# A change to a kernel

A Trainium2 kernel in Tile. Each change is traced through the code before it is run; then its result is given, and at the end why.

## The inputs

From the reference program:

~~~python
kernel_name = 'mk_xattn_ffn_d1_seqx_r4_3b9cda'
~~~

The reference program's inputs, by name, type and shape:

~~~text
x: float32 [8, 256, 512]
ctx_2048: float32 [8, 256, 512]
mask_Bx1x2048_fk1: float32 [8, 1, 512]
L0_xattn_Wq: float32 [256, 256]
L0_xattn_bq: float32 [256]
L0_xattn_Wk: float32 [256, 256]
L0_xattn_bk: float32 [256]
L0_xattn_Wv: float32 [256, 256]
L0_xattn_bv: float32 [256]
L0_ffn_router_w: float32 [8, 512]
L0_ffn_shared_gate: float32 [352, 512]
L0_ffn_shared_up: float32 [352, 512]
L0_ffn_shared_down: float32 [512, 352]
L0_ffn_w_gate: float32 [8, 352, 512]
L0_ffn_w_up: float32 [8, 352, 512]
L0_ffn_w_down: float32 [8, 512, 352]
~~~

## The kernel

This version passes the check below. Parts that the changes do not touch are left out, as marked.

~~~python
from collections import deque
from contextlib import ExitStack
import concourse.bass as bass
import concourse.tile as tile
from concourse import mybir
from concourse.masks import make_identity, make_upper_triangular
from concourse._compat import with_exitstack
F32 = mybir.dt.float32
BF16 = mybir.dt.bfloat16
I32 = mybir.dt.int32
AF = mybir.ActivationFunctionType
ALU = mybir.AluOpType
AX = mybir.AxisListType
PSUM = bass.MemoryType.PSUM
P = 128
B, C, T = 8, 256, 512
HEADS, HD = 16, 16
E, I = 8, 352
NKC = T // P
ICH = [(0, 128), (128, 128), (256, 96)]
ECH = [(0, 128), (128, 128), (I - 128, 128)]
BIG = 1.0e6
EPS = 1e-5
NG = 4
NSTEP = 4
NB = B - 1
ROWS = 2 * NB * P
NT = 2 * 2 * NB + E - 1
# ... lines 29 to 46 left out
    w_up: bass.AP,
    w_down: bass.AP,
    out: bass.AP,
):
    nc = tc.nc
    ctx.enter_context(tc.manual_schedule())
    def pool(name, bufs, **kw):
        return ctx.enter_context(tc.tile_pool(name=name, bufs=bufs, **kw))
    const = pool("const", 1)
    wts = pool("wts", 1)
    one = pool("one", 1)
# ... lines 58 to 68 stand in the diff
        if turn[0]:
            nc.vector.tensor_copy(dst, ps)
        else:
            nc.scalar.copy(dst, ps)
    S = {}
    def load_batch(b, queues=None):
        q1, q2 = queues or (nc.sync, nc.sync)
        xt = two.tile([P, 2, T], F32, tag="x", name=f"x{b}")
        q1.dma_start(out=xt, in_=x[b].rearrange("(h p) t -> p h t", p=P))
        mb = one.tile([P, T], F32, tag="mb", name=f"mb{b}")
        q2.dma_start(out=mb, in_=mask[b, 0].partition_broadcast(P))
        ct = one.tile([P, 2, T], F32, tag="ctx", name=f"ctx{b}")
# ... lines 81 to 87 stand in the diff
    load_batch(0, (nc.sync, nc.scalar))
    wk_nat, wv_nat = load_square(Wk), load_square(Wv)
    ident = const.tile([P, P], F32, name="ident")
# ... lines 91 to 97 stand in the diff
        for a in range(2):
            row = NG * side + 2 * a
            nc.scalar.dma_start(out=bnat[row : row + 2, :, a, :], in_=by_group[a])
    alpha = const.tile([P, 2, 2, NG // 2], F32, name="alpha")
    beta = const.tile([P, 2, 2], F32, name="beta")
    mine = const.tile([P, 2], F32, name="mine")
    pt = ps_m.tile([P, 2, 2, NG // 2], F32, tag="mm", name="pt")
    nc.tensor.transpose(
        pt.rearrange("p s a c -> p (s a c)"), bnat.rearrange("r j a d -> r (j a d)"), ident[: 2 * NG, : 2 * NG]
    )
    nc.vector.tensor_scalar(alpha[:, 0], pt[:, 0], 0.25, None, ALU.mult)
    nc.vector.tensor_copy(alpha[:, 1], pt[:, 1])
    for a in range(2):
        r = HD * (1 - a)
        R0, R1, R2 = (rowis[:, r + i : r + i + 1] for i in range(3))
        nc.vector.tensor_reduce(mine[:, a : a + 1], rowis[:, HD * a : HD * a + HD], AX.X, ALU.add)
        nc.vector.tensor_scalar(beta[:, 0, a : a + 1], R0, -BIG, None, ALU.mult)
        nc.vector.tensor_add(beta[:, 1, a : a + 1], R0, R1)
        for R, big in ((R1, -BIG), (R0, BIG)):
            nc.vector.scalar_tensor_tensor(
                alpha[:, 0, a], R.to_broadcast([P, 2]), big, alpha[:, 0, a], ALU.mult, ALU.add
# ... lines 119 to 128 left out
    before = const.tile([P, P], BF16, name="before")
    make_upper_triangular(nc, before, 1.0, diag=False)
# ... lines 131 to 133 left out
    upto = const.tile([P, E, E], F32, name="upto")
    nc.gpsimd.memset(upto, 0.0)
    for e in range(E):
        nc.gpsimd.memset(base0[:, e : e + 1], float(ROWS * e))
        nc.gpsimd.memset(upto[:, e, : e + 1], 1.0)
    tv = const.tile([P, NT], F32, name="tv")
    nc.gpsimd.iota(tv, [[1, NT]], channel_multiplier=0, allow_small_or_imprecise_dtypes=True)
    HIT = const.tile([P, NB, 2, 2, E], F32, name="HIT")
    POS = const.tile([P, NB, 2, 2], F32, name="POS")
    WT = const.tile([P, NB, 2, 2], F32, name="WT")
    HZ = []
    for i in range(2):
        HZ.append(const.tile([P, I], BF16, name=f"hz{i}"))
    bvb = const.tile([P, C], F32, name="bvb")
    NM = []
    for i in range(2):
        nm = const.tile([P, NSTEP, P], F32, name=f"nm{i}")
        nc.gpsimd.memset(nm, 0.0)
        NM.append(nm)
    xs = dram.tile([E * ROWS, T], BF16, name="xs")
    gu16 = dram.tile([E, 2, I, T], BF16, name="gu16")
    d16 = dram.tile([E, T, I], BF16, name="d16")
    ys = dram.tile([NT * P, T], F32, name="ys")
    ACC = [[dram.tile([P, T], F32, name=f"accd{b}_{tt}") for tt in range(2)] for b in range(NB)]
    WqT = wts.tile([P, 2, 2, 4, 2, HD], F32, name="WqT")
    WkT = wts.tile([P, 2, 2, 4, 2, HD], F32, name="WkT")
    WvT = wts.tile([P, 2, C], F32, name="WvT")
    def turn_square(nat):
        pt = ps_m.tile([P, 2, 2, P], F32, tag="mm", name="pt")
        for kc in range(2):
            for oh in range(2):
                nc.tensor.transpose(pt[:, kc, oh, :], nat[:, oh, kc * P : (kc + 1) * P], ident)
        return pt.rearrange("p k o c -> p k (o c)")
    guT = wts.tile([P, E, 2, NKC, I], BF16, name="guT")
    dT = wts.tile([P, E, 3, T], BF16, name="dT")
# ... lines 169 to 175 stand in the diff
            nc.tensor.transpose(pt[:, kc, :], nat[:, kc * P : (kc + 1) * P], ident[:E, :E])
        nc.vector.tensor_copy(sguT[:, 1, :, I:], pt)
# ... lines 178 to 184 stand in the diff
                for kc in range(NKC):
                    nc.tensor.transpose(pt[:, kc, :n], nat[:n, kc * P : (kc + 1) * P], ident[:n, :n])
# ... lines 187 to 193 stand in the diff
                for ic, (i0, n) in enumerate(ICH):
                    nc.tensor.transpose(pt[:n, ic, :], nat[:, i0 : i0 + n], ident)
                cols = slice(hc * P, (hc + 1) * P)
                evacuate(dst[:, 0:2, cols], pt[:, 0:2, :])
                evacuate(dst[: ICH[2][1], 2, cols], pt[: ICH[2][1], 2, :])
            return go
        def of(gate, up, down, gu, d):
            for m, W in ((0, gate), (1, up)):
                for ic in range(3):
                    yield lambda W=W, m=m, ic=ic: up_rows(W, gu[:, m], ic)
            for hc in range(NKC):
                yield lambda hc=hc: down_rows(down, d, hc)
        todo = list(of(shared_gate, shared_up, shared_down, sguT, sdT))
        ahead = deque()
        def one_more():
            while todo and len(ahead) < 3:
                ahead.append(todo.pop(0)())
            ahead.popleft()()
        return [(0.5, one_more)] * len(todo)
    def expert_weights():
# ... lines 214 to 217 left out
        def turned(e, i):
            if i < 2:
                nc.sync.dma_start_transpose(out=guT[:, e, i], in_=gu16[e, i])
            else:
                nc.sync.dma_start_transpose(out=dT[:, e, 0:2], in_=d16[e, :, : 2 * P])
                nc.sync.dma_start_transpose(out=dT[:, e, 2], in_=d16[e, :, I - P :])
                nc.gpsimd.memset(dT[: 3 * P - I, e, 2], 0.0)
        return [[lambda e=e, i=i, f=f: f(e, i) for e in range(E) for i in range(3)] for f in (cast, turned)]
    def norm_stats(row):
        mv = four.tile([P, 2], F32, tag="mv", name="mv")
        st = two.tile([P, 6], F32, tag="st", name="st")
        nc.vector.bn_stats(st, row)
        nc.vector.bn_aggr(mv, st)
        ve = two.tile([P, 1], F32, tag="ve", name="ve")
        nc.vector.tensor_scalar(ve, mv[:, 1:2], EPS, None, ALU.add)
        rs = four.tile([P, 1], F32, tag="rs", name="rs")
        nc.gpsimd.tensor_tensor(rs, ve, mhalf, ALU.pow)
        return mv, rs
    def mask_context(b):
        s = S[b]
        for i in range(2):
            nc.gpsimd.tensor_mul(s["ctx"][:, i, :], s["ctx"][:, i, :], s["mb"])
    def start_stats(b, i):
        s = S[b]
        s["stats", i] = norm_stats(s["x"][:, i, :])
    def start_norm(b, engine):
        s = S[b]
# ... lines 245 to 251 stand in the diff
        if only in (None, 0):
            V = two.tile([P, 4, HEADS // 2, 3, HD], F32, tag="V", name=f"V{b}")
            nc.gpsimd.memset(V[:, :, :, 1, :].rearrange("p s h d -> p (s h) d"), 1.0)
            S[b]["V"] = V
        V = S[b]["V"]
        ct = S[b]["ctx"]
        by_pair = lambda t: t.rearrange("p (h o d) -> p o h d", o=2, d=HD)
        for sc in range(4) if only is None else [only]:
            ps = ps_m.tile([P, C], F32, tag="mm", name="psv")
            for kc in range(2):
                nc.tensor.matmul(
                    ps, ct[:, kc, sc * P : (sc + 1) * P], WvT[:, kc, :], start=(kc == 0), stop=(kc == 1)
                )
            for odd in range(2):
                nc.vector.scalar_tensor_tensor(
                    V[:, sc, :, 2 * odd, :],
                    by_pair(bvb)[:, odd], mcol[:, b * 4 + sc : b * 4 + sc + 1], by_pair(ps)[:, odd],
                    ALU.mult, ALU.add,
                )
    QK = {}
    EXTRA = {}
    def extra_rows(G, side, engine):
        b, g = divmod(G, NG)
        if True:
            for a in range(2):
                t = three.tile([P, T], F32, tag="extra", name=f"extra{side}_{G + a}")
                engine.tensor_scalar(
                    t, S[b]["mb"], alpha[:, side, a, g // 2 : g // 2 + 1], beta[:, side, a : a + 1],
                    ALU.mult, ALU.add,
                )
                EXTRA[G + a, side] = t
    def project_qk(G, side):
        b, g = divmod(G, NG)
        W, rhs = ((WqT, S[b]["xm"]), (WkT, S[b]["ctx"]))[side]
        ps = ps_m.tile([P, T], F32, tag="mm", name="psk" if side else "psq")
        for kc in range(2):
            nc.tensor.matmul(
                ps, W[:, kc, g // 2].rearrange("p j a d -> p (j a d)"), rhs[:, kc, :],
                start=(kc == 0), stop=(kc == 1),
            )
        for a in range(2):
            t = four.tile([P, T], F32, tag="qk"[side], name=f"{'qk'[side]}{G + a}")
            nc.vector.scalar_tensor_tensor(
                t, ps, mine[:, a : a + 1], EXTRA.pop((G + a, side)), ALU.mult, ALU.add
            )
            QK.setdefault(G + a, []).append(t)
    def row_max(G, tci, half, tag="s1"):
        q, k = QK[G]
        ps = ps_s.tile([P, 2, T], F32, tag=tag, name=tag)
        for jj in range(2):
            r = slice(32 * (2 * half + jj), 32 * (2 * half + jj) + 32)
            nc.tensor.matmul(ps[:, jj, :], q[r, tci * P : (tci + 1) * P], k[r, :], start=True, stop=True)
        c0 = 64 * half + HD * (1 - G % 2) + 2
        nc.vector.reduce_max(NM[G % 2][:, tci, c0 : c0 + 33 : 32], ps, axis=AX.X)
    def take_max(G):
        q, _ = QK[G]
        ps = ps_m.tile([P, T], F32, tag="mm", name="psn")
        for tci in range(NSTEP):
# ... lines 310 to 312 left out
    def exp_scores(G, sc, half):
        q, k = QK[G]
        if (G, sc) not in ET:
            ET[G, sc] = {}
        ps = ps_s.tile([P, 2, T], F32, tag="s2", name="s2")
        for jj in range(2):
            r = slice(32 * (2 * half + jj), 32 * (2 * half + jj) + 32)
            nc.tensor.matmul(ps[:, jj, :], k[r, sc * P : (sc + 1) * P], q[r, :], start=True, stop=True)
        e = three.tile([P, 2, T], F32, tag="e", name="e")
        nc.scalar.activation(e, ps, AF.Exp)
        ET[G, sc][half] = e
    AVT = {}
    def attend(G, sc):
        b, g = divmod(G, NG)
        V = S[b]["V"]
        if sc == 0:
            AVT[G] = ps_av.tile([P, T], F32, tag="av", name="av")
        et = ET.pop((G, sc))
        for j in (2, 3, 0, 1):
            nc.tensor.matmul(
                AVT[G][32 * j : 32 * j + 32, :],
                V[:, sc, 2 * g + j // 2, j % 2 : j % 2 + 2, :].rearrange("p o d -> p (o d)"),
                et[j // 2][:, j % 2, :],
                start=(sc == 0),
                stop=(sc == NSTEP - 1),
            )
    UT = {}
    def divide_copy(G):
        u = one.tile([P, T], F32, tag="u", name=f"u{G}")
        nc.scalar.copy(u, AVT.pop(G))
        UT[G] = u
    OT = {}
    def divide(G):
        b, g = divmod(G, NG)
        u = UT.pop(G)
        ps = ps_m.tile([P, NSTEP, P], F32, tag="mm", name="psd")
        for tci in range(NSTEP):
            nc.tensor.transpose(ps[:, tci, :], u[:, tci * P : (tci + 1) * P], ident)
        if g % 2 == 0:
            OT[b, g // 2] = one.tile([P, NSTEP, 2, 4, HD], F32, tag="O", name=f"O{G}")
        blocks = ps.rearrange("p c (h k d) -> p (c h) k d", k=4, d=HD)
        rd = two.tile([P, 2 * NSTEP, 2, 1], F32, tag="rd16", name="rd")
        nc.vector.reciprocal(rd[:, :, :, 0], blocks[:, :, 1:3, 0])
        m = mcol[:, 4 * b : 4 * b + 4].rearrange("p (c o) -> p c o", o=1)
        by_c = rd.rearrange("p (c h) o x -> p c (h o x)", h=2)
        nc.vector.tensor_mul(by_c, by_c, m.to_broadcast([P, NSTEP, 4]))
        for o in range(2):
            nc.vector.tensor_mul(
                OT[b, g // 2][:, :, g % 2, o::2, :],
                ps.rearrange("p c (h k d) -> p c h k d", k=4, d=HD)[:, :, :, 3 * o, :],
                rd.rearrange("p (c h) o x -> p c h o x", h=2)[:, :, :, o, :].to_broadcast([P, NSTEP, 2, HD]),
            )
    def residual(b, tt):
        s = S[b]
        ps = ps_m.tile([P, T], F32, tag="mm", name="psx")
# ... lines 368 to 374 stand in the diff
        S[b]["tstats", tt] = norm_stats(S[b]["acc", tt])
    def token_norm(b, tt):
        s = S[b]
# ... lines 378 to 384 stand in the diff
    def late(tag):
        if tag not in LATE:
            LATE[tag] = one.tile([P, 4, T], BF16, tag=tag, name="late_" + tag)
        return LATE[tag]
    def turn_tokens(b, tt):
# ... lines 390 to 396 stand in the diff
        for kc in range(NKC):
            nc.tensor.transpose(ps[:, kc, :], xn[:, kc * P : (kc + 1) * P], ident)
        cols = slice(tt * P, (tt + 1) * P)
        nc.scalar.copy(s["xT"][:, :, cols], ps)
        if b >= NB:
            nc.gpsimd.tensor_copy(s["xTb"][:, :, cols], s["xT"][:, :, cols])
        else:
            s["xnb", tt] = two.tile([P, T], BF16, tag="xnb", name="xnb")
            nc.gpsimd.tensor_copy(s["xnb", tt], xn)
    def route(b):
        sm = lambda nm, n=E: one.tile([P, 2, n], F32, tag="r_" + nm, name=nm)
# ... lines 408 to 410 left out
        def logits():
            ps = ps_m.tile([P, 2, E], F32, tag="mm", name="psr")
            for tt in range(2):
                nc.tensor.transpose(ps[:, tt, :], S[b]["logT"][:, tt * P : (tt + 1) * P], ident[:E, :E])
# ... lines 415 to 421 left out
        def weights():
# ... lines 423 to 426 left out
        def pick(i):
            left = t["w"] if i == 0 else t["left"]
            best = sm("best", 1)
            t[i] = hit = HIT[:, b, i] if b < NB else sm(f"hit{i}")
# ... lines 431 to 433 left out
        def first(i):
            first, hit = sm("first", 1), t[i]
            nc.vector.reduce_max(first[:, :, 0], hit, axis=AX.X)
            nc.vector.tensor_tensor(hit, hit, wide(first), ALU.is_equal)
            if i == 0:
                t["left"] = sm("left")
                nc.vector.scalar_tensor_tensor(t["left"], hit, -2.0, t["w"], ALU.mult, ALU.add)
        def combine():
            nc.vector.tensor_add(t[0], t[0], t[1])
            comb16 = one.tile([P, 2, E], BF16, tag="r_comb16", name="comb16")
            nc.vector.tensor_mul(comb16, t["w"], t[0])
            comb = sm("comb")
            nc.vector.tensor_scalar(comb, comb16, 0.5, None, ALU.mult)
            S[b]["comb"] = comb
        def of_choice(x):
            return x.rearrange("p (o t) e -> p o t e", o=1).to_broadcast([P, 2, 2, E])
        def share():
            w16 = one.tile([P, 2, E], BF16, tag="r_comb16", name="comb16")
            nc.vector.tensor_copy(w16, t["w"])
            part = one.tile([P, 2, 2, E], F32, tag="r_part", name="part")
            nc.vector.scalar_tensor_tensor(part, HIT[:, b], 0.5, of_choice(w16), ALU.mult, ALU.mult)
            nc.vector.reduce_sum(WT[:, b], part, axis=AX.X)
            t["h16"] = h16 = one.tile([P, 2, E], BF16, tag="r_h16", name="h16")
            nc.vector.tensor_add(h16, t[0], t[1])
        def count():
            h16 = t["h16"]
            ps = ps_m.tile([P, 3, E], F32, tag="mm", name="psc")
            nc.tensor.matmul(ps[:, 0], before, h16[:, 0], start=True, stop=True)
            nc.tensor.matmul(ps[:, 1], before, h16[:, 1], start=True, stop=False)
# ... lines 463 to 467 left out
            nc.vector.tensor_tensor(
                row, ps[:, 0:2], start.rearrange("p (o e) -> p o e", o=1).to_broadcast([P, 2, E]), ALU.add
            )
            NEXT[0] = two.tile([P, E], F32, tag="r_next", name="next")
            nc.vector.tensor_add(NEXT[0], start, ps[:, 2])
        def place():
            part = one.tile([P, 2, 2, E], F32, tag="r_part", name="part")
            nc.vector.tensor_mul(part, HIT[:, b], of_choice(t["row"]))
            nc.vector.reduce_sum(POS[:, b], part, axis=AX.X)
            at = two.tile([P, 2, 2], I32, tag="r_at", name="at")
            nc.vector.tensor_copy(at, POS[:, b])
            for tt in range(2):
                for i in range(2):
                    nc.gpsimd.indirect_dma_start(
                        xs[:, :], bass.IndirectOffsetOnAxis(ap=at[:, i, tt : tt + 1], axis=0),
                        S[b]["xnb", tt][:, :], None,
                    )
        return [
            (0.15, logits), (0.0, shift), (0.0, weights), (0.0, lambda: pick(0)), (0.0, lambda: first(0)),
            (0.0, lambda: pick(1)), (0.0, lambda: first(1)),
        ] + ([(0.0, share), (0.4, count), (0.0, place)] if b < NB else [(0.0, combine)])
    NEXT = [base0]
    M = {}
    def expert_map():
        sm = lambda nm, n: one.tile([P] + n, F32, tag="m_" + nm, name=nm)
# ... lines 493 to 495 left out
        def tiles():
            n = t["n"] = sm("n", [E])
            nc.vector.tensor_sub(n, NEXT[0], base0)
            full = sm("wide", [E, 2 * NB])
            thr = row8(tv[:, : 2 * NB]).to_broadcast([P, E, 2 * NB])
            nc.vector.tensor_scalar(n, n, 1.0 / P, None, ALU.mult)
            nc.vector.tensor_tensor(full, col(n).to_broadcast([P, E, 2 * NB]), thr, ALU.is_gt)
            nc.vector.reduce_sum(n, full, axis=AX.X)
        def ends():
            part = sm("part", [E, E])
            nc.vector.tensor_mul(part, upto, row8(t["n"]).to_broadcast([P, E, E]))
            t["end"] = end = sm("end", [E])
            nc.vector.reduce_sum(end, part, axis=AX.X)
            t["shift"] = shift = sm("shift", [E])
            nc.vector.tensor_sub(shift, end, t["n"])
            nc.vector.scalar_tensor_tensor(shift, shift, float(P), base0, ALU.mult, ALU.subtract)
        def experts():
            t["past"] = past = sm("wide", [NT, E - 1])
            nc.vector.tensor_tensor(
                past, row8(t["end"][:, : E - 1]).to_broadcast([P, NT, E - 1]),
# ... lines 516 to 519 left out
            M["e"] = ei = one.tile([P, NT], I32, tag="m_ei", name="ei")
            nc.vector.tensor_copy(ei, e)
        def rows():
# ... lines 523 to 528 left out
            nc.vector.scalar_tensor_tensor(r, tv, float(P), r, ALU.mult, ALU.subtract)
            M["row"] = ri = one.tile([P, NT], I32, tag="m_ri", name="ri")
            nc.vector.tensor_scalar(ri, r, float((E * ROWS) - P), None, ALU.min)
        def back():
            flat = "p b i t -> p (b i t)"
            part = sm("wide", [4 * NB, E])
            nc.vector.tensor_mul(
                part, HIT.rearrange("p b i t e -> p (b i t) e"), row8(t["shift"]).to_broadcast([P, 4 * NB, E])
            )
            y = sm("y", [4 * NB])
            nc.vector.reduce_sum(y, part, axis=AX.X)
            M["y"] = yi = one.tile([P, NB, 2, 2], I32, tag="m_yi", name="yi")
            nc.vector.tensor_add(yi.rearrange(flat), y, POS.rearrange(flat))
        return [(0.0, f) for f in (tiles, ends, experts, rows, back)]
    def expert_tiles():
# ... lines 544 to 546 left out
        def registers(what, t, engine, most):
            if t % PIECE == 0:
                n = min(PIECE, NT - t)
                _, rs = nc.values_load_multi_w_load_instructions(
                    M[what][0:1, t : t + n], engines=(engine,), min_val=0, max_val=most
                )
                M[what, engine] = {**M.get((what, engine), {}), **{t + i: r for i, r in enumerate(rs)}}
            return M[what, engine][t]
        def fetch(t):
            if t < NT:
                row = registers("row", t, mybir.EngineType.SP, E * ROWS - P)
                XT[t] = late("ctx")[:, t % 4, :].rearrange("p (k n) -> p k n", n=P)
                nc.sync.dma_start_transpose(out=XT[t], in_=xs[bass.ds(row, P), :])
# ... lines 560 to 567 stand in the diff
                        ps, xT[:, kc, :], guT[:, bass.ds(e, 1), m, kc, :].rearrange("p o i -> p (o i)"),
                        start=(kc == 0), stop=(kc == NKC - 1),
                    )
            th = two.tile([P, I], F32, tag="th", name="eth")
            nc.scalar.activation(th, pg, AF.Tanh, scale=0.5)
# ... lines 573 to 579 stand in the diff
            evacuate(HT[t], ps)
# ... lines 581 to 593 stand in the diff
        for t in range(NT + 2):
            if t == 0:
                todo.append((0.0, lambda: [fetch(i) for i in range(AHEAD)]))
            if t < NT:
                todo.append((1.3, lambda t=t: gate_up_of(t)))
            if 2 <= t:
                todo.append((0.7, lambda t=t: down_of(t - 2)))
            if 1 <= t <= NT:
                todo.append((0.2, lambda t=t: turn_h(t - 1)))
# ... lines 603 to 609 stand in the diff
            for g, i in ((both[:, 0, :], 0), (both[:, 1, :], 1)):
                nc.gpsimd.indirect_dma_start(
                    g, None, ys[:, :], bass.IndirectOffsetOnAxis(ap=M["y"][:, b, i, tt : tt + 1], axis=0)
                )
        def add(b, tt):
            a, *gs = S[b].pop(("back", tt))
            for i, g in enumerate(gs):
                nc.vector.scalar_tensor_tensor(a, g, WT[:, b, i, tt : tt + 1], a, ALU.mult, ALU.add)
            nc.sync.dma_start(out=out[b, tt * P : (tt + 1) * P, :], in_=a)
        tiles = [(b, tt) for b in range(NB) for tt in range(2)]
        todo = [lambda: fetch(*tiles[0])]
        for this, nxt in zip(tiles, tiles[1:] + [None]):
            def go(this=this, nxt=nxt):
                if nxt:
                    fetch(*nxt)
# ... lines 625 to 631 stand in the diff
        def product(ps, m, ic, more=0):
# ... lines 633 to 644 stand in the diff
            t["th"] = th
        def first():
            nc.vector.scalar_tensor_tensor(hs[e][:, 0:2, :], t["th"], 1.0, t[1], ALU.add, ALU.mult)
# ... lines 648 to 655 stand in the diff
            nc.vector.scalar_tensor_tensor(hs[e][:n, 2, :], th[:n, :], 1.0, t["gu"][:n, 1, :], ALU.add, ALU.mult)
# ... lines 657 to 739 stand in the diff
    for nat, dst, scale in ((wq_nat, WqT, 0.25), (wk_nat, WkT, 1.0)):
        pt = turn_square(nat)
        for kc in range(2):
            for a in range(2):
                by_row = pt[:, kc, :].rearrange("p (c a j d) -> p c a j d", c=2, a=2, j=4)[:, :, a]
                at = dst[:, kc, :, :, a, :]
                if scale == 1.0:
                    nc.scalar.copy(at, by_row)
                else:
                    nc.scalar.mul(at, by_row, scale)
# ... lines 750 to 756 stand in the diff
    nc.tensor.transpose(pt, mnat, ident[: B * 4, : B * 4])
    nc.vector.tensor_copy(mcol, pt)
    nc.sync.dma_start(out=bvb, in_=bv.partition_broadcast(P))
    project_qk(0, 0)
    extra_rows(0, 1, nc.vector)
    project_qk(0, 1)
    for r in range(8 + LEAD):
        row_max(r // 8, r % 8 // 2, r % 2, ("s1", "s2")[r % 2])
        if r % 2 == 1 and r < 8:
            project_v(0, r // 2)
        if r == 7:
            take_max(0)
        if r == 0:
# ... lines 770 to 775 stand in the diff
    nc.gpsimd.memset(blank, 0.0)
    def clear(e):
        nc.sync.dma_start(
# ... lines 779 to 803 stand in the diff
                st, half = divmod(h, 2)
                R = 8 * (G + 1) + h + LEAD
# ... lines 806 to 831 stand in the diff
                if g == 1 and h in (2, 3) and b + 1 < B:
# ... lines 833 to 844 stand in the diff
    def some(n):
        for _ in range(min(n, len(behind))):
            behind.popleft()()
    attend(last - 1, NSTEP - 1)
    divide_copy(last - 1)
    some(3)
    divide(last - 1)
    some(3)
    residual(B - 1, 1)
    token_stats(B - 1, 1)
    some(3)
    token_norm(B - 1, 1)
# ... lines 857 to 863 stand in the diff
    for _, go in back:
        go()
_INS = [
    "x", "ctx_2048", "mask_Bx1x2048_fk1",
    "L0_xattn_Wq", "L0_xattn_bq", "L0_xattn_Wk", "L0_xattn_bk", "L0_xattn_Wv", "L0_xattn_bv",
    "L0_ffn_router_w", "L0_ffn_shared_gate", "L0_ffn_shared_up", "L0_ffn_shared_down",
    "L0_ffn_w_gate", "L0_ffn_w_up", "L0_ffn_w_down",
]
_OUTS = [((B, C, T), "float32")]
def kernel(**inputs):
    import numpy as _np
# ... lines 875 to 880 left out
    for name in _INS:
        a = _np.ascontiguousarray(inputs[name])
        arrays[f"in_{name}_dram"] = a
        args.append(nc.dram_tensor(f"in_{name}_dram", a.shape, _mybir.dt.from_np(a.dtype), kind="ExternalInput").ap())
    for i, (shape, dtype) in enumerate(_OUTS):
        dt = _mybir.dt.from_np(_np.dtype(dtype))
        args.append(nc.dram_tensor(f"out_{i}_dram", shape, dt, kind="ExternalOutput").ap())
# ... lines 888 to 892 left out
~~~

## The check

Each version is built for the chip and then run in the instruction-level simulator with its race detector on. The run must end, and the outputs must be finite and agree with the reference within bounds. A version can fail by a data race, a semaphore race, a deadlock, NaN or inf, wrong values, a read of memory that it has not written, or a refusal by the build. The simulator fills memory that was never written with NaN and refuses most reads of bytes that still belong to an earlier tile. Tile gives a tile its slot at its first write; tiles of one tag take their slots in the order in which the code first writes them, while other ready work may be reordered; a deadlock over slots is found when the kernel is built.

## Change 1, to the kernel above

~~~diff
--- before.py
+++ after.py
@@ -58,11 +58,17 @@
     two = pool("two", 2)
     three = pool("three", 3)
     four = pool("four", 4)
-    six = pool("six", 6)
+    five = pool("five", 5)
     dram = pool("dram", 1, space=bass.MemoryType.DRAM)
     ps_s = pool("ps_s", 1, space=PSUM)
     ps_av = pool("ps_av", 1, space=PSUM)
-    ps_m = pool("ps_m", 3, space=PSUM)
+    ps_m = pool("ps_m", 2, space=PSUM)
+    ring = [0]
+    def bank(shape, dt, name, own=False):
+        ring[0] = (ring[0] + 1) % 3
+        if own or ring[0] == 0:
+            return ps_m.tile(shape, dt, tag="long", name=name, bufs=1)
+        return ps_m.tile(shape, dt, tag="mm", name=name)
     turn = [0]
     def evacuate(dst, ps):
         turn[0] ^= 1
@@ -81,7 +87,7 @@
         q1.dma_start(out=ct, in_=src[b].rearrange("(h p) t -> p h t", p=P))
         S[b] = {"x": xt, "mb": mb, "ctx": ct}
     def load_square(W):
-        nat = six.tile([P, 2, C], F32, tag="acc", name="wnat")
+        nat = five.tile([P, 2, C], F32, tag="acc", name="wnat")
         nc.scalar.dma_start(out=nat, in_=W.rearrange("(o p) c -> p o c", p=P))
         return nat
     wq_nat = load_square(Wq)
@@ -91,7 +97,7 @@
     make_identity(nc, ident)
     rowis = const.tile([P, 32], F32, name="rowis")
     nc.vector.tensor_reduce(rowis, ident.rearrange("p (j r) -> p r j", j=4), AX.X, ALU.add)
-    bnat = six.tile([2 * NG, 4, 2, HD], F32, tag="acc", name="bnat")
+    bnat = five.tile([2 * NG, 4, 2, HD], F32, tag="acc", name="bnat")
     nc.vector.memset(bnat, 0.0)
     for side, bias in enumerate((bq, bk)):
         by_group = bias.rearrange("(c a j d) -> a c j d", a=2, j=4, d=HD)
@@ -169,7 +175,7 @@
     sguT = wts.tile([P, 2, NKC, I + E], F32, name="sguT")
     sdT = wts.tile([P, 3, T], F32, name="sdT")
     def load_router():
-        nat = six.tile([E, T], F32, tag="acc", name="wnat")
+        nat = five.tile([E, T], F32, tag="acc", name="wnat")
         nc.sync.dma_start(out=nat, in_=router_w)
         pt = ps_m.tile([P, NKC, E], F32, tag="mm", name="pt")
         for kc in range(NKC):
@@ -178,7 +184,7 @@
     def weight_thunks():
         def up_rows(W, dst, ic):
             i0, n = ICH[ic]
-            nat = six.tile([P, T], F32, tag="acc", name="wnat")
+            nat = five.tile([P, T], F32, tag="acc", name="wnat")
             nc.sync.dma_start(out=nat[:n, :], in_=W[i0 : i0 + n, :])
             def go():
                 pt = ps_m.tile([P, NKC, P], F32, tag="mm", name="pt")
@@ -187,7 +193,7 @@
                 evacuate(dst[:, :, i0 : i0 + n], pt[:, :, :n])
             return go
         def down_rows(W, dst, hc):
-            nat = six.tile([P, I], F32, tag="acc", name="wnat")
+            nat = five.tile([P, I], F32, tag="acc", name="wnat")
             nc.sync.dma_start(out=nat, in_=W[hc * P : (hc + 1) * P, :])
             def go():
                 pt = ps_m.tile([P, 3, P], F32, tag="mm", name="pt")
@@ -245,7 +251,7 @@
         s["xm"] = xm = one.tile([P, 2, T], F32, tag="xm", name=f"xm{b}")
         for i in range(2):
             mv, rs = s["stats", i]
-            nc.vector.tensor_scalar(xm[:, i, :], s["x"][:, i, :], mv[:, 0:1], rs, ALU.subtract, ALU.mult)
+            engine.tensor_scalar(xm[:, i, :], s["x"][:, i, :], mv[:, 0:1], rs, ALU.subtract, ALU.mult)
         for i in range(2):
             engine.tensor_mul(xm[:, i, :], xm[:, i, :], s["mb"])
     def project_v(b, only=None):
@@ -368,7 +374,7 @@
         O = OT.pop((b, tt)).rearrange("p c g j d -> p c (g j d)")
         for tci in range(NSTEP):
             nc.tensor.transpose(ps[:, tci * P : (tci + 1) * P], O[:, tci, :], ident)
-        acc = six.tile([P, T], F32, tag="acc", name=f"acc{b}_{tt}")
+        acc = five.tile([P, T], F32, tag="acc", name=f"acc{b}_{tt}")
         nc.vector.tensor_add(acc, s["x"][:, tt, :], ps)
         s["acc", tt] = acc
     def token_stats(b, tt):
@@ -378,7 +384,7 @@
         acc = s["acc", tt]
         mv, rs = s.pop(("tstats", tt))
         xn = one.tile([P, T], F32, tag="rd", name="xn")
-        nc.vector.tensor_scalar(xn, acc, mv[:, 0:1], rs, ALU.subtract, ALU.mult)
+        nc.gpsimd.tensor_scalar(xn, acc, mv[:, 0:1], rs, ALU.subtract, ALU.mult)
         nc.gpsimd.tensor_add(acc, acc, xn)
         s["xn", tt] = xn
     LATE = {}
@@ -390,7 +396,7 @@
         s = S[b]
         xn = s.pop(("xn", tt))
         if tt == 0:
-            s["xT"] = one.tile([P, NKC, C], F32, tag="xT", name=f"xT{b}")
+            s["xT"] = two.tile([P, NKC, C], F32, tag="xT", name=f"xT{b}")
             if b >= NB:
                 s["xTb"] = late("xm")[:, 0:2, :].rearrange("p a (k c) -> p (a k) c", c=C)
         ps = ps_m.tile([P, NKC, P], F32, tag="mm", name="pst")
@@ -560,8 +566,8 @@
         def gate_up_of(t):
             e = registers("e", t, mybir.EngineType.PE, E - 1)
             xT = XT.pop(t)
-            pg = ps_m.tile([P, I], F32, tag="mm", name="eg")
-            pu = ps_m.tile([P, I], F32, tag="mm", name="eu")
+            pg = bank([P, I], F32, "eg")
+            pu = bank([P, I], F32, "eu")
             for kc in range(NKC):
                 for m, ps in ((0, pg), (1, pu)):
                     nc.tensor.matmul(
@@ -573,7 +579,7 @@
             nc.vector.scalar_tensor_tensor(HZ[t % 2], th, 1.0, pu, ALU.add, ALU.mult)
             fetch(t + AHEAD)
         def turn_h(t):
-            ps = ps_m.tile([P, 3, P], BF16, tag="mm", name="pht")
+            ps = bank([P, 3, P], BF16, "pht")
             for ic, (i0, n) in enumerate(ECH):
                 nc.tensor.transpose(ps[:, ic, :], HZ[t % 2][:, i0 : i0 + n], identb)
             HT[t] = two.tile([P, 3, P], BF16, tag="hT", name="hT")
@@ -581,13 +587,13 @@
         def down_of(t):
             e = M["e", mybir.EngineType.PE][t]
             ht = HT.pop(t)
-            ps = ps_m.tile([P, T], F32, tag="mm", name="ey")
+            ps = bank([P, T], F32, "ey")
             for ic in range(3):
                 nc.tensor.matmul(
                     ps, ht[:, ic, :], dT[:, bass.ds(e, 1), ic, :].rearrange("p o t -> p (o t)"),
                     start=(ic == 0), stop=(ic == 2),
                 )
-            y = six.tile([P, T], F32, tag="acc", name="ey")
+            y = five.tile([P, T], F32, tag="acc", name="ey")
             nc.scalar.copy(y, ps)
             nc.sync.dma_start(out=ys[t * P : (t + 1) * P, :], in_=y)
         todo = []
@@ -603,7 +609,7 @@
         return todo
     def gather_back():
         def fetch(b, tt):
-            a = six.tile([P, T], F32, tag="acc", name="back")
+            a = five.tile([P, T], F32, tag="acc", name="back")
             nc.sync.dma_start(out=a, in_=ACC[b][tt])
             both = two.tile([P, 2, T], F32, tag="x", name="yg")
             S[b]["back", tt] = a, both[:, 0, :], both[:, 1, :]
@@ -625,7 +631,7 @@
                 add(*this)
             todo.append(go)
         return [(0.0, f) for f in todo]
-    def gate_up(get, gu, dt, tag, hs, e, b):
+    def gate_up(get, gu, dt, tag, hs, e, b, own=False):
         t = {}
         chunks = ICH if e is None else ECH
         unit = 0.44 if dt == BF16 else 1.72
@@ -633,12 +639,12 @@
             i0, n = chunks[ic]
             n += more
             xT = get()
-            for kc in range(NKC):
-                nc.tensor.matmul(
+            return [
+                lambda kc=kc: nc.tensor.matmul(
                     ps, gu[:, m, kc, i0 : i0 + n], xT[:, kc, :], start=(kc == 0), stop=(kc == NKC - 1)
                 )
-        def whole(m):
-            t[m] = ps_m.tile([P, 2, C], F32, tag="mm", name="pg" if m == 0 else "pu")
+                for kc in range(NKC)
+            ]
         def gate():
             th = two.tile([P, 2, C], F32, tag="th", name="th")
             nc.scalar.activation(th, t[0], AF.Tanh, scale=0.5)
@@ -648,8 +654,9 @@
         n = chunks[2][1]
         def rest(m):
             if m == 0:
-                t["gu"] = ps_m.tile([P, 2, C], F32, tag="mm", name="pgu")
-            product(t["gu"][:n, m, :], m, 2) if e is not None or m == 0 else product(t["gu"][: n + E, m, :], m, 2, E)
+                hs[e] = two.tile([P, 3, C], dt, tag="h" + tag, name="h", bufs=1 if dt == F32 else 2)
+                t["gu"] = bank([P, 2, C], F32, "pgu", own)
+            return product(t["gu"][:n, m, :], m, 2) if e is not None or m == 0 else product(t["gu"][: n + E, m, :], m, 2, E)
         def last():
             th = two.tile([P, C], F32, tag="th", name="th")
             nc.scalar.activation(th[:n, :], t["gu"][:n, 0, :], AF.Tanh, scale=0.5)
@@ -657,83 +664,108 @@
             if e is None:
                 S[b]["logT"] = logT = one.tile([E, C], F32, tag="logT", name="logT")
                 nc.scalar.copy(logT, t["gu"][n : n + E, 1, :])
-        def part(m, ic, *more):
-            def go():
-                if ic == 0:
-                    whole(m)
-                product(t[m][:, ic, :], m, ic)
-                for f in more:
-                    f()
-            return unit, go
-        def begin():
-            hs[e] = two.tile([P, 3, C], dt, tag="h" + tag, name="h", bufs=1 if dt == F32 else 2)
-            rest(0)
-        return [
-            (unit, begin), (unit, lambda: (rest(1), last())),
-            part(0, 0), part(0, 1, gate), part(1, 0), part(1, 1, first),
-        ]
-    def down(b, h, d, e, tt):
+        def part(m, ic):
+            if ic == 0:
+                t[m] = bank([P, 2, C], F32, "pg" if m == 0 else "pu", own)
+            return product(t[m][:, ic, :], m, ic)
+        def fine(begin, end=None):
+            todo = []
+            def go(kc):
+                if kc == 0:
+                    todo.extend(begin())
+                todo[kc]()
+                if kc == NKC - 1 and end:
+                    end()
+            return [(unit / NKC, lambda kc=kc: go(kc)) for kc in range(NKC)]
+        return (
+            fine(lambda: rest(0)) + fine(lambda: rest(1), last)
+            + fine(lambda: part(0, 0)) + fine(lambda: part(0, 1), gate)
+            + fine(lambda: part(1, 0)) + fine(lambda: part(1, 1), first)
+        )
+    def down(b, get, d, e, tt, own=False):
         s = S[b]
-        ps = ps_m.tile([P, T], F32, tag="mm", name="psy")
-        for ic, (i0, n) in enumerate(ICH if e is None else ECH):
+        t = {}
+        chunks = ICH if e is None else ECH
+        def go(ic):
+            i0, n = chunks[ic]
+            if ic == 0:
+                t[0] = bank([P, T], F32, "psy", own)
             nc.tensor.matmul(
-                ps, h[:n, ic, tt * P : (tt + 1) * P], d[:n, ic, :], start=(ic == 0), stop=(ic == 2)
+                t[0], get()[:n, ic, tt * P : (tt + 1) * P], d[:n, ic, :], start=(ic == 0), stop=(ic == 2)
             )
-        acc = s["acc", tt]
-        scale = 0.5 if e is None else s["comb"][:, tt, e : e + 1]
-        nc.vector.scalar_tensor_tensor(acc, ps, scale, acc, ALU.mult, ALU.add)
-    def ffn_units(b):
+            if ic == 2:
+                acc = s["acc", tt]
+                scale = 0.5 if e is None else s["comb"][:, tt, e : e + 1]
+                nc.vector.scalar_tensor_tensor(acc, t[0], scale, acc, ALU.mult, ALU.add)
+        return [(0.86 if e is None else 0.22, lambda ic=ic: go(ic)) for ic in range(3)]
+    def shared_units(b, own):
         hs = {}
+        units = gate_up(lambda: S[b]["xT"], sguT, F32, "s", hs, None, b, own)
+        for tt in range(2):
+            units += down(b, lambda: hs[None], sdT, None, tt, own)
+            if b < NB:
+                def keep(tt=tt):
+                    nc.sync.dma_start(out=ACC[b][tt], in_=S[b]["acc", tt])
+                us, go = units.pop()
+                units.append((us, lambda go=go, keep=keep: (go(), keep())))
+        return units
+    def dense_units(b):
+        hs = {}
+        def joined(parts, n):
+            return [
+                (sum(us for us, _ in parts[i : i + n]), lambda i=i: [go() for _, go in parts[i : i + n]])
+                for i in range(0, len(parts), n)
+            ]
         def gu_of(e):
-            if e is None:
-                return gate_up(lambda: S[b]["xT"], sguT, F32, "s", hs, e, b)
-            return gate_up(lambda: S[b]["xTb"], guT[:, e], BF16, "", hs, e, b)
+            return joined(gate_up(lambda: S[b]["xTb"], guT[:, e], BF16, "", hs, e, b), NKC)
         def down_of(e):
-            d = sdT if e is None else dT[:, e]
-            cost = 2.6 if e is None else 0.66
-            return [(cost, lambda tt=tt: down(b, hs[e], d, e, tt)) for tt in range(2)]
+            return joined(down(b, lambda: hs[e], dT[:, e], e, 0) + down(b, lambda: hs[e], dT[:, e], e, 1), 3)
         def store(tt):
             nc.sync.dma_start(out=out[b, tt * P : (tt + 1) * P, :], in_=S[b]["acc", tt])
-        def keep(tt):
-            nc.sync.dma_start(out=ACC[b][tt], in_=S[b]["acc", tt])
         short = deque(route(b))
-        def mixed(parts):
-            todo = []
-            for i, part in enumerate(parts):
-                todo.append(part)
-                if i >= 1:
-                    for _ in range(2 if i >= 2 else 1):
-                        if short:
-                            todo.append(short.popleft())
-            return todo + list(short)
-        if b < NB:
-            d = down_of(None)
-            return mixed(gu_of(None) + [(d[tt][0], lambda tt=tt: (d[tt][1](), keep(tt))) for tt in range(2)])
-        units = [None] + list(range(E))
-        todo = mixed(gu_of(None) + down_of(None) + gu_of(0) + gu_of(1))
-        for before, e in zip(units[1:], units[3:]):
-            todo += down_of(before) + gu_of(e)
-        todo += down_of(units[-2])
-        last = down_of(units[-1])
-        todo += [
-            (last[tt][0], lambda tt=tt: (last[tt][1](), store(tt))) for tt in range(2)
-        ]
+        fine = shared_units(b, False)
+        units = joined(fine[:24], NKC) + joined(fine[24:], 3) + gu_of(0) + gu_of(1)
+        todo = []
+        for i, part in enumerate(units):
+            todo.append(part)
+            if i >= 1:
+                for _ in range(2 if i >= 2 else 1):
+                    if short:
+                        todo.append(short.popleft())
+        for e in range(E):
+            d = down_of(e)
+            if e == E - 1:
+                d = [(us, lambda tt=tt, go=go: (go(), store(tt))) for tt, (us, go) in enumerate(d)]
+            todo += d + (gu_of(e + 2) if e + 2 < E else [])
         return todo
     last = B * NG
     LEAD = 2
     STEPS = 8 * NG
-    def fixed(g, h):
-        us = 1.3 + 0.45 + (1.8 if g % 2 == 0 and h in (2, 4) else 0) + (0.45 if g == 1 and h >= 4 else 0)
-        return us + (0.5 if h in (1, 6) or g % 2 == 0 and h in (4, 7) else 0)
+    SHARED = [
+        (8, 1), (9, 3), (10, 1), (11, 3),
+        (13, 3), (15, 3), (17, 2),
+        (23, 3), (24, 1), (25, 2), (27, 2),
+        (29, 1), (31, 2), (STEPS + 1, 1), (STEPS + 4, 1), (STEPS + 7, 1),
+    ]
+    SOONER = [
+        (8, 2), (9, 3), (10, 3), (11, 4), (12, 1), (13, 3), (14, 1), (15, 4), (16, 3),
+        (17, 1), (18, 1), (19, 1), (20, 1), (21, 1), (22, 1),
+    ]
+    def spread(plan, items, at):
+        items = [go for _, go in items]
+        for n, count in at:
+            while len(plan) <= n:
+                plan.append([])
+            for _ in range(count):
+                plan[n].append(items.pop(0))
+        assert not items
     def deal(plan, items, first, end):
-        room = [max(0.3, 3.5 - fixed(*divmod(n, 8))) for n in range(first, end)]
-        upto = [sum(room[: i + 1]) / sum(room) for i in range(len(room))]
-        total, us, n = sum(x for x, _ in items), 0.0, 0
+        total, us, n = sum(x for x, _ in items), 0.0, first
         for x, go in items:
             us += x
-            while n + 1 < len(room) and us > upto[n] * total + 0.01:
+            while n + 1 < end and us > (n + 1 - first) / (end - first) * total + 0.01:
                 n += 1
-            plan[first + n].append(go)
+            plan[n].append(go)
     for i in range(2):
         start_stats(0, i)
     extra_rows(0, 0, nc.vector)
@@ -750,7 +782,7 @@
     nc.scalar.copy(WvT, turn_square(wv_nat))
     start_norm(0, nc.vector)
     mask_context(0)
-    mnat = six.tile([B * 4, P], F32, tag="acc", name="mnat")
+    mnat = five.tile([B * 4, P], F32, tag="acc", name="mnat")
     nc.sync.dma_start(out=mnat, in_=mask.rearrange("b o (c p) -> (b o c) p", p=P))
     mcol = const.tile([P, B * 4], F32, name="mcol")
     pt = ps_m.tile([P, B * 4], F32, tag="mm", name="pt")
@@ -770,6 +802,7 @@
             load_router()
     weights = weight_thunks()
     casts, turns = expert_weights()
+    V_AT = [(1, 4), (2, 4), (3, 2), (3, 4)]
     KEPT = 3
     behind = []
     blank = two.tile([P, T], BF16, tag="xnb", name="blank")
@@ -779,25 +812,33 @@
             out=xs[e * ROWS : (e + 1) * ROWS, :].rearrange("(n p) t -> p n t", p=P),
             in_=blank.rearrange("p (o t) -> p o t", o=1).to_broadcast([P, ROWS // P, T]),
         )
+    later = []
     for b in range(B):
-        plan = [[] for _ in range(STEPS)]
+        plan = later + [[] for _ in range(STEPS - len(later))]
         if b == 0:
-            deal(plan, [(1.0, lambda e=e: clear(e)) for e in range(E)], 8, STEPS)
-            deal(plan, weights, 0, STEPS)
+            spread(plan, [(1.0, lambda e=e: clear(e)) for e in range(E)], [(3 * e + 8, 1) for e in range(E)])
+            spread(plan, weights, [(n, 1) for n in (7, 11, 13, 15, 16, 23, 24, 27, 29, 31)])
         if 1 <= b <= 4:
             for n in range(6):
                 plan[5 * n + 1].append(casts.pop(0))
         if 2 <= b <= 5:
             for n in range(6):
                 plan[5 * n + 3].append(turns.pop(0))
+        if 0 < b:
+            short = route(b - 1)
         if 0 < b < B - 1:
-            deal(plan, ffn_units(b - 1), 7, 22)
+            spread(plan, short, [(n, 1) for n in range(13, 23)])
+            spread(plan, shared_units(b - 1, True), SHARED)
         elif b == B - 1:
-            deal(plan, ffn_units(b - 1), 7, 15)
-            deal(plan, expert_map(), 14, 17)
+            spread(plan, short, [(12, 2), (13, 2), (14, 2), (15, 2), (16, 1), (17, 1)])
+            spread(plan, expert_map(), [(17, 1), (18, 2), (19, 1), (27, 1)])
+            spread(plan, shared_units(b - 1, True), SOONER)
             tiles = expert_tiles()
             behind = tiles[-3 * KEPT - 3 :]
-            deal(plan, tiles[: -3 * KEPT - 3], 17, STEPS)
+            plan[20].append(tiles.pop(0)[1])
+            deal(plan, tiles[: -3 * KEPT - 3], 21, STEPS)
+        later = plan[STEPS:]
+        plan = plan[:STEPS]
         for g in range(NG):
             G = NG * b + g
             for h in range(8):
@@ -806,26 +847,20 @@
                 if R // 8 < last:
                     row_max(R // 8, (R % 8) // 2, R % 2)
                 exp_scores(G, st, 1 - half)
+                if half == 0 and st > 0:
+                    attend(G, st - 1)
+                if G > 0 and h == 0:
+                    attend(G - 1, NSTEP - 1)
+                    divide_copy(G - 1)
                 if h == 8 - LEAD and G + 1 < last:
                     take_max(G + 1)
-                if half == 0 and st > 0:
-                    attend(G, st - 1)
                 if G > 0:
                     pb, pg = divmod(G - 1, NG)
-                    if h == 0:
-                        attend(G - 1, NSTEP - 1)
-                        divide_copy(G - 1)
-                    elif h == 1:
+                    if h == 1:
                         divide(G - 1)
-                    elif h == 4 and pg % 2 == 1:
-                        residual(pb, pg // 2)
-                    elif h == 5 and pg % 2 == 1:
-                        token_stats(pb, pg // 2)
-                    elif h == 6 and pg % 2 == 1:
-                        token_norm(pb, pg // 2)
-                    elif h == 7 and pg % 2 == 1:
-                        turn_tokens(pb, pg // 2)
-                if g == 0 and h == 5 and b + 1 < B:
+                    elif pg % 2 == 1:
+                        {2: residual, 4: token_stats, 5: token_norm, 7: turn_tokens}.get(h, lambda *_: None)(pb, pg // 2)
+                if g == 0 and h == 6 and b + 1 < B:
                     load_batch(b + 1)
                 if g == 1 and h == 0 and b + 1 < B:
                     mask_context(b + 1)
@@ -833,12 +868,12 @@
                     start_stats(b + 1, h - 2)
                 if g == 1 and h == 5 and b + 1 < B:
                     start_norm(b + 1, nc.gpsimd)
-                if g == 1 and h >= 4 and b + 1 < B:
-                    project_v(b + 1, h - 4)
+                if (g, h) in V_AT and b + 1 < B:
+                    project_v(b + 1, V_AT.index((g, h)))
                 if g % 2 == 0 and h in (0, 2) and G + 2 < last:
                     extra_rows(G + 2, h // 2, nc.gpsimd)
-                if g % 2 == 0 and h in (2, 4) and G + 2 < last:
-                    project_qk(G + 2, h // 2 - 1)
+                if g % 2 == 0 and h in (3, 5) and G + 2 < last:
+                    project_qk(G + 2, (h - 3) // 2)
                 for go in plan[8 * g + h]:
                     go()
     behind = deque(go for _, go in behind)
@@ -857,7 +892,7 @@
     some(99)
     turn_tokens(B - 1, 1)
     back = deque(gather_back())
-    for us, go in ffn_units(B - 1):
+    for us, go in dense_units(B - 1):
         go()
         if us > 0.3 and back:
             back.popleft()[1]()
~~~

### Trace

1. Hunks in order.
- Tag "acc" goes from 6 slots to 5.
- `ps_m` goes from 3 to 2 slots for "mm", plus tag "long" with `bufs=1`, served by `bank`.
- The norms of `start_norm` and `token_norm` move to gpsimd.
- `xT` goes from one slot to two.
- Expert tiles take their PSUM from `bank`.
- `gate_up` and `down` are cut into single-matmul units with an `own` flag.
- `ffn_units` splits into `shared_units` and `dense_units`.
- `deal` becomes linear, and `spread` places units at SHARED and SOONER.
- `later` carries steps over a batch end.
- In the main loop, attend, residual, load_batch, project_v and project_qk move.

2. PSUM space. s1 and s2 are [P,2,T] F32, 4 KiB or two banks each, so 4 banks. av takes 1, mm 2, long 1. That totals 8 of 8, so it fits.

3. Do the list counts match?
- `shared_units` yields 24 + 6 = 30 units.
- SHARED: 1+3+1+3+3+3+2 = 16, +3+1+2+2 = 24, +1+2+1+1+1 = 30.
- SOONER: 2+3+3+4 = 12, +1+3+1+4+3 = 24, then six ones = 30.
- Weights: 10 units at 10 places. Route: 10 units over steps 13..22, or 2+2+2+2+1+1 = 10.
- expert_map: 1+2+1+1 = 5.

The assert in `spread` holds.

4. Are values ready when read? With SHARED, units 0..7 (rest 0 and rest 1, then `last`) are done at step 11, and logits runs at 13. With SOONER, eight units are done at step 10 and logits runs at 12. `turn_tokens(b-1, 1)` runs at step 7, ahead of the first product at step 8. In batch 7, count is at 16, place and `tiles` at 17, rows at 19, fetch at 20. Every producer precedes its reader.

5. ctx, mb and xm have one slot each. `load_batch(b+1)` is now at g=0, h=6; the last readers of ctx(b) are `project_qk` at g=0, h=5, and of mb(b) `extra_rows` at h=2. Both come earlier in the code. xm(b+1) is written at g=1, h=5, after its predecessor's last read at g=0, h=3. `row_max` reaches G+2 at h=6, after the k projection at h=5. These orders hold.

6. Extra rows: three slots, four tiles (h=0 and h=2), with the first consumed by `project_qk` at h=3. The fourth write on gpsimd waits for a DVE read one step later. Does the DVE need gpsimd in between? Step 2 has no planned items, apart from a few setup pieces that are not there either. Step 18 holds `pick(1)` or the map's ends and experts; their printed lines are on vector, and a few are left out. A turn at 18 puts a memset on gpsimd that nothing there reads. `token_stats` with its pow is at h=4, after the projection. No cycle is seen in the printed lines.

7. acc with five slots. acc(b-1,0), acc(b-1,1), acc(b,0) and acc(b,1) live together at most near the batch boundary. In batch 0, acc(0,0) lives with three weight loads, which makes four. Five slots suffice.

8. New gpsimd operands: `x`, `xn`, `acc`, `xm`, `mv` and `rs` are all SBUF fp32, so the rule that GpSimd cannot touch PSUM (PSUM page of the Trainium skill) is met.

9. Tag "long" in batches 1..6. With `own=True` the order is pgu, pg, pu, psy0, psy1, each read out before the next opens: `last` before pg, `gate` before pu, `first` before psy0. The carry from batch b runs at steps 1, 4, 7 of the next, and the next plan opens at step 8. No overlap.

10. Tag "long" in batch 7, where two users meet. Of the 30 SOONER units, 24 are placed by step 16. psy0 takes steps 17, 18, 19 and psy1 takes 20, 21, 22: `ic == 0` at 20 writes the long bank, `ic == 1` adds at 21, and `ic == 2` at 22 adds and then DVE reads `t[0]`.
Expert tiles: `plan[20].append(tiles.pop(0)[1])` is the fetch only, and `deal(plan, tiles[...], 21, STEPS)` starts at 21. The total is 32·1.3 + 30·0.7 + 31·0.2 = 68.8 over 11 steps, 6.25 a step. Step 21 takes gu0 (1.3), gu1 (2.6), turn0 (2.8), gu2 (4.1), down0 (4.8), turn1 (5.0); gu3 at 6.3 passes to 22.

11. Do these take "long"? `bank` gives it whenever `ring[0] == 0`, one call in three. Step 21 calls it 2+2+1+2+1+1 = 9 times, so three get the long slot whatever the phase, the first of them no later than gu1's eg. Code order on TensorE is: psy1 ic 1, an expert tile's first write into long, ..., psy1 ic 2.

12. Can that slot be free? It is held by psy1 until its last accessor, the DVE `scalar_tensor_tensor` of step 22, which needs the ic 2 matmul. With `bufs=1` there is no other slot. The expert matmul waits for psy1's release; psy1's last matmul stands behind it on the same engine. Unlike step 6, both ends are on TensorE, which the Trainium skill's TensorE page describes as completing matmuls in program order. With `tc.manual_schedule()` entered, the emitted order is presumably the code's, so the wait closes a cycle. Only a scheduler that lifts the ic 2 matmul over the blocked expert matmul would escape; how manual_schedule treats this is not printed.

13. Tail: `dense_units` joins pieces so one bank tile is open at a time, with route tiles on "mm". Between its pieces only `back` runs, and that uses no PSUM. The `some(n)` calls run whole expert units, each opening and closing its banks. No fault.

14. Weighing. Data order, counts and PSUM size close. The single long bank, shared at step 21 of the last batch between an unfinished psy and expert tiles, does not. The forecast is a slot deadlock found when the kernel is built; the doubt is whether scheduling may reorder TensorE work around it.

Verdict before the run: it deadlocks (chance of passing: 22 in 100).

### Result

The version deadlocked.

~~~text
DeadlockException: Deadlock detected!
Tile eg_5904 (needed by I-5906, InstMatmult from kernel.py::573) is waiting for a slot of tag 'long' of pool 'ps_m' (bufs=1); all of that tag's slots are held by psy_5667.
If the tiles on a line above must be live at the same time, raise bufs= for their tag or give some of them another tag.
  line 923, in kernel: with _tile.TileContext(nc) as tc:
~~~

## Trying a fix

Steps 10 to 12 of the trace found this. `psy_5667` is the second shared `psy`, opened at step 20 of the last batch, and `eg_5904` is an expert tile that `deal` starts at step 21. With `bufs=1`, `psy` must finish within step 20, so SOONER's last three units belong there.

~~~diff
--- before.py
+++ after.py
@@ -750,5 +750,5 @@
     SOONER = [
         (8, 2), (9, 3), (10, 3), (11, 4), (12, 1), (13, 3), (14, 1), (15, 4), (16, 3),
-        (17, 1), (18, 1), (19, 1), (20, 1), (21, 1), (22, 1),
+        (17, 1), (18, 1), (19, 1), (20, 3),
     ]
     def spread(plan, items, at):
~~~

SOONER still adds up to 24 + 3 + 3 = 30. The second `psy` is opened, summed and read by the vector add within step 20, before `deal` places an expert product at step 21, so no expert tile meets a half-built sum in tag "long". PSUM stays at eight banks. The risk left is a second fault that the build had not reached, in the tail or the moved gpsimd work; the printed orders show none. Chance of passing: 82 in 100.

The patched version passed the check.

The run confirms that closing the second `psy` in step 20 removes the deadlock; it was not run on a chip. The patch cures the fault and gives up spreading that tile's matmuls over three steps. "must finish within step 20" is false: `spread` fills `plan[21]` before `deal`, so `(20, 1), (21, 2)` would also precede the expert tiles. No printed place shows the same slip. No run tested the other hunks alone.

## Why change 1 failed

The deciding rule comes from the message and the code: a slot is reused only after its holder's last use, so with one slot, and each engine kept to the code's order by `tc.manual_schedule()`, no other tile of the tag may be opened between the pieces of a sum. Before the change, `down` opened its tile, issued three matmuls and added the result within one unit, and tag "mm" had three slots.

The ring's phase fixes where the fault strikes. Seven `shared_units` make 5 `bank` calls each, 35 in all, so `ring[0]` is 2 and the first `eg` turns it to 0.

On a chip. The build stops while the instructions are being ordered, so no program exists and nothing reaches a chip.

The trace in hindsight. The forecast was right. Steps 10 to 12 decided it: 30 units, 68.8 over 11 steps, and 9 calls in step 21 all recount.

Step 7 is false: "acc(b-1,0), acc(b-1,1), acc(b,0) and acc(b,1) live together". In code order acc(b-1,0) ends at step 31 of batch b and acc(b,1) is first written at step 2 of the next batch, so three live together.

Step 11 left the phase open; the count of earlier calls settles it. Step 12 guessed at `tc.manual_schedule()`; the result settles that the matmul was not lifted over the blocked one. Step 6 rested partly on left-out lines; the patched version passes with the same `extra_rows` order. Its sentence "A turn at 18 puts a memset on gpsimd" is false: `plan[5 * n + 3]` takes six turns a batch in the order `for e in range(E) for i in range(3)`, so step 18 (n = 3) always gets `i` = 0, a transpose with no memset, and the memsets of `i` = 2 fall at steps 13 and 28.

To carry over. When a tile's use is cut into units spread over steps, check that its last matmul and its reader come before the first write of the tile that needs its slot (with one slot, the tag's next tile), counting the ring's phase and the step where the next kind of work begins.
